# A change to a kernel

A Trainium2 kernel in Tile for eight cores. Each change is traced through the code before it is run; then its result is given, and at the end why.

## The inputs

From the reference program:

~~~python
kernel_name = 'mk_prb_d2_jaxref_r8_df7edb'
~~~

The reference program's inputs, by name, type and shape, before any split over the cores:

~~~text
L0_attn_hidden_states: bfloat16 [1, 2048, 256]
L0_attn_q_w: bfloat16 [256, 256]
L0_attn_q_b: bfloat16 [256]
L0_attn_k_w: bfloat16 [256, 256]
L0_attn_k_b: bfloat16 [256]
L0_attn_v_w: bfloat16 [256, 256]
L0_attn_v_b: bfloat16 [256]
L0_attn_o_w: bfloat16 [256, 256]
L0_attn_o_b: bfloat16 [256]
L0_ffn_w_gate: bfloat16 [256, 1024]
L0_ffn_w_up: bfloat16 [256, 1024]
L0_ffn_w_down: bfloat16 [1024, 256]
L1_attn_Wq: bfloat16 [256, 2048]
L1_attn_bq: bfloat16 [2048]
L1_attn_Wk: bfloat16 [256, 2048]
L1_attn_bk: bfloat16 [2048]
L1_attn_Wv: bfloat16 [256, 2048]
L1_attn_bv: bfloat16 [2048]
L1_attn_Wo: bfloat16 [2048, 256]
L1_attn_bo: bfloat16 [256]
L1_ffn_Wg: bfloat16 [16, 256]
L1_ffn_W1: bfloat16 [16, 176, 256]
L1_ffn_W3: bfloat16 [16, 176, 256]
L1_ffn_W2: bfloat16 [16, 256, 176]
L1_ffn_Ws1: bfloat16 [352, 256]
L1_ffn_Ws3: bfloat16 [352, 256]
L1_ffn_Ws2: bfloat16 [256, 352]
~~~

## The kernel

This version passes the check below.

~~~python
from contextlib import ExitStack
import numpy as np
import concourse.bass as bass
from concourse import mybir
from concourse.masks import make_identity
AF = mybir.ActivationFunctionType
ALU = mybir.AluOpType
AX = mybir.AxisListType
BF = mybir.dt.bfloat16
F32 = mybir.dt.float32
ALL8 = ("core_a", "core_b", "hbm")
GROUPS = [list(range(8))]
SHIFT = 16.0
R_MIN, R_MAX = 1e-28, 1e26
E_ = mybir.EngineType
SCALE = 1.0 / float(np.sqrt(np.float32(128)))
def input_shard_spec():
    return {
        "L0_attn_hidden_states": (None, ALL8, None),
        "L1_attn_Wk": (None, ALL8),
        "L1_attn_bk": (ALL8,),
        "L1_attn_Wv": (None, ALL8),
        "L1_attn_bv": (ALL8,),
        "L1_attn_Wo": (ALL8, None),
        "L1_ffn_W1": (ALL8, None, None),
        "L1_ffn_W3": (ALL8, None, None),
        "L1_ffn_W2": (ALL8, None, None),
    }
def kernel(tc, ins, outs):
    nc = tc.nc
    out = outs[0]
    ins = {n: h[tuple(slice(None) for _ in h.shape)] for n, h in ins.items()}
    PE = mybir.EngineType.PE
    def exchange(dst, src, **kw):
        red = "reduce" in kw
        with tc.collective(replica_groups=GROUPS, shared_outs=[dst], shared_ins=[src] if red else [], sems=1) as cc:
            (recv,) = cc.sems
            inc = cc.remote_dma_broadcast_einops(dst, src, remote_sem=recv, **kw)
            cc.wait_inc(recv, inc, acquire=[dst], acquire_for_writing=[src] if red else [])
    with (
        tc.sbuf_pool(name="w", bufs=1) as wp,
        tc.sbuf_pool(name="work", bufs=2) as wk,
        tc.sbuf_pool(name="pt", bufs=4) as ppt,
        tc.psum_pool(name="ps", bufs=3) as pss,
        tc.psum_pool(name="pa", bufs=2) as psa,
        ExitStack() as stk,
        tc.manual_schedule(engines={PE}),
    ):
        def S(dtype=F32):
            return pss.tile([128, 2, 512], F32, name="s", tag="s")
        def A(shape, dtype=F32):
            return psa.tile(shape, dtype, name="a", tag="a")
        def W(shape, dtype, name):
            return wp.tile(shape, dtype, name=name)
        l0cm = tc.sbuf_pool(name="l0", bufs=1)
        l0 = l0cm.__enter__()
        def L(shape, dtype, name, bufs=1):
            return l0.tile(shape, dtype, name=name, bufs=bufs)
        kvb = L([128, 768], BF, "kvb")
        nc.vector.memset(kvb[:], 0.0)
        idn = W([128, 128], BF, "idn")
        make_identity(nc, idn[:])
        nhalf = W([128, 2], F32, "nhalf")
        nc.vector.memset(nhalf[:], -0.5)
        warm = W([128, 2], F32, "warm")
        nc.scalar.activation(warm[:], nhalf[:], AF.Exp)
        x_sb = L([128, 2, 256], BF, "x_sb")
        wn = {}
        for n in ("k", "v", "q", "o"):
            wn[n] = L([128, 2, 256], BF, "wn" + n)
        def wload(e, n):
            e.dma_start(out=wn[n][:], in_=ins[f"L0_attn_{n}_w"].rearrange("(t p) d -> p t d", p=128))
        nc.sync.dma_start(out=x_sb[:], in_=ins["L0_attn_hidden_states"][0].rearrange("(t p) d -> p t d", p=128))
        wload(nc.scalar, "k")
        for i, n in enumerate(("k", "v")):
            nc.sync.dma_start(out=kvb[0:1, i * 256:(i + 1) * 256], in_=ins[f"L0_attn_{n}_b"].rearrange("(a c) -> a c", a=1))
        nc.sync.dma_start(out=kvb[0:1, 512:768], in_=ins["L0_attn_q_b"].rearrange("(a c) -> a c", a=1))
        zero = W([128, 512], BF, "zero")
        nc.vector.memset(zero[:], 0.0)
        wg = L([128, 2, 1024], BF, "wg")
        wu = L([128, 2, 1024], BF, "wu")
        nc.scalar.dma_start(out=wg[:], in_=ins["L0_ffn_w_gate"].rearrange("(k p) c -> p k c", p=128))
        wload(nc.sync, "v")
        wload(nc.sync, "q")
        nc.sync.dma_start(out=wu[:], in_=ins["L0_ffn_w_up"].rearrange("(k p) c -> p k c", p=128))
        brow = L([32, 128], BF, "brow")
        nc.vector.memset(brow[:], 0.0)
        nc.sync.dma_start(out=brow[2:18, :], in_=ins["L1_attn_bq"].rearrange("(c d) -> c d", d=128))
        nc.sync.dma_start(out=brow[18:20, :], in_=ins["L1_attn_bk"].rearrange("(c d) -> c d", d=128))
        nc.sync.dma_start(out=brow[20:22, :], in_=ins["L1_attn_bv"].rearrange("(c d) -> c d", d=128))
        wload(nc.sync, "o")
        wd = L([128, 2, 4, 256], BF, "wd")
        nc.sync.dma_start(out=wd[:], in_=ins["L0_ffn_w_down"].rearrange("(g p j) d -> p g j d", g=2, j=4))
        ob = L([128, 256], BF, "ob")
        nc.sync.dma_start(out=ob[:], in_=ins["L0_attn_o_b"].partition_broadcast(128))
        wgn = W([16, 256], BF, "wgn")
        nc.sync.dma_start(out=wgn[:], in_=ins["L1_ffn_Wg"])
        wq = W([128, 2, 2048], BF, "wq")
        nc.sync.dma_start(out=wq[:], in_=ins["L1_attn_Wq"].rearrange("(k p) c -> p k c", p=128))
        def rows352(name, src):
            t = W([128, 3, 256], BF, name)
            nc.sync.dma_start(out=t[:, 0:2, :], in_=src[0:256, :].rearrange("(t p) d -> p t d", p=128))
            nc.sync.dma_start(out=t[0:96, 2, :], in_=src[256:352, :])
            return t
        s1n = rows352("s1n", ins["L1_ffn_Ws1"])
        s3n = rows352("s3n", ins["L1_ffn_Ws3"])
        s2n = W([128, 2, 352], BF, "s2n")
        nc.sync.dma_start(out=s2n[:], in_=ins["L1_ffn_Ws2"].rearrange("(k p) i -> p k i", p=128))
        bo = W([128, 256], BF, "bo")
        nc.sync.dma_start(out=bo[:], in_=ins["L1_attn_bo"].partition_broadcast(128))
        wkk = W([128, 2, 256], BF, "wkk")
        wvv = W([128, 2, 256], BF, "wvv")
        nc.sync.dma_start(out=wkk[:], in_=ins["L1_attn_Wk"].rearrange("(k p) c -> p k c", p=128))
        nc.sync.dma_start(out=wvv[:], in_=ins["L1_attn_Wv"].rearrange("(k p) c -> p k c", p=128))
        e1n = rows352("e1n", ins["L1_ffn_W1"].rearrange("e i d -> (e i) d"))
        e3n = rows352("e3n", ins["L1_ffn_W3"].rearrange("e i d -> (e i) d"))
        e2n = W([128, 2, 2, 176], BF, "e2n")
        for k in range(2):
            nc.sync.dma_start(out=e2n[:, k], in_=ins["L1_ffn_W2"][:, k * 128:(k + 1) * 128, :].rearrange("e p i -> p e i"))
        wo = W([128, 2, 256], BF, "wo")
        nc.sync.dma_start(out=wo[:], in_=ins["L1_attn_Wo"].rearrange("(h p) d -> p h d", p=128))
        onesrow = L([128, 256], BF, "onesrow")
        nc.vector.memset(onesrow[:], 0.0)
        nc.vector.memset(onesrow[0:1, :], 1.0)
        v0 = L([128, 2, 16, 17], BF, "v0")
        nc.vector.memset(v0[:, :, :, 16:17], 1.0)
        vv = W([128, 16, 2, 129], BF, "vv")
        nc.vector.memset(vv[:, :, :, 128:129], 1.0)
        sel = L([16, 8, 16], BF, "sel")
        nc.gpsimd.memset(sel[:], 0.0)
        nc.gpsimd.affine_select(out=sel[:], in_=sel[:], pattern=[[0, 8], [-1, 16]], compare_op=ALU.not_equal, fill=1.0, base=0, channel_multiplier=1)
        bdm = L([128, 8], F32, "bdm")
        nc.gpsimd.memset(bdm[:], 1.0)
        nc.gpsimd.affine_select(out=bdm[:], in_=bdm[:], pattern=[[-16, 8]], compare_op=ALU.is_ge, fill=0.0, base=0, channel_multiplier=1)
        nc.gpsimd.affine_select(out=bdm[:], in_=bdm[:], pattern=[[16, 8]], compare_op=ALU.is_ge, fill=0.0, base=15, channel_multiplier=-1)
        def layernorm(src, t, hi, nm):
            st = W([128, 6], F32, f"{nm}st{t}")
            mv = W([128, 2], F32, f"{nm}mv{t}")
            ve = W([128, 1], F32, f"{nm}ve{t}")
            rs = W([128, 1], F32, f"{nm}rs{t}")
            nc.vector.bn_stats(st[:], src[:, t, :])
            nc.vector.bn_aggr(mv[:], st[:])
            nc.vector.tensor_scalar(ve[:], mv[:, 1:2], 1e-5, None, ALU.add)
            nc.gpsimd.tensor_tensor(rs[:], ve[:], nhalf[:, 0:1], ALU.pow)
            nc.vector.tensor_scalar(hi, src[:, t, :], mv[:, 0:1], rs[:], ALU.subtract, ALU.mult)
            def low(lo, e):
                xf = W([128, 256], F32, f"{nm}xf{t}")
                nc.vector.tensor_scalar(xf[:], src[:, t, :], mv[:, 0:1], rs[:], ALU.subtract, ALU.mult)
                e.tensor_tensor(lo, xf[:], hi, ALU.subtract)
            return low
        def busy(ap, n):
            for i in range(n):
                nc.tensor.matmul(ap, lhsT=idn[:], rhs=zero[:], start=True, stop=True)
        wu_ps = S()[:, 0, :]
        for i in range(8):
            nc.tensor.matmul(wu_ps, lhsT=zero[:, 0:128], rhs=zero[:, 0:512], start=(i == 0), stop=(i == 7))
        xn = L([128, 2, 2, 256], BF, "xn")
        lnx = [layernorm(x_sb, t, xn[:, t, 0, :], "ln0") for t in range(2)]
        wkvT = L([128, 2, 2, 256], BF, "wkvT")
        for m, n in enumerate(("k", "v")):
            tp = S()[:].bitcast(BF)[:, 0, 0:512].rearrange("p (k o) -> p k o", k=2)
            for k in range(2):
                for t in range(2):
                    nc.tensor.transpose(tp[:, k, t * 128:(t + 1) * 128], wn[n][:, t, k * 128:(k + 1) * 128], idn[:])
            nc.scalar.copy(wkvT[:, :, m, :], tp)
        xnT = L([128, 2, 2, 2, 128], BF, "xnT")
        for t in range(2):
            tp = A([128, 2, 128], BF)
            for k in range(2):
                nc.tensor.transpose(tp[:, k, :], xn[:, t, 0, k * 128:(k + 1) * 128], idn[:])
            nc.vector.tensor_copy(xnT[:, 0, t], tp[:])
        for t in range(2):
            lnx[t](xn[:, t, 1, :], nc.gpsimd)
        kvp = S()
        busy(kvp[:, 0, :], 3)
        for t in range(2):
            for k in range(2):
                nc.tensor.matmul(kvp[:, t, :], lhsT=xnT[:, 0, t, k, :], rhs=wkvT[:, k].rearrange("p a b -> p (a b)"), start=(k == 0), stop=False)
        tp = A([128, 2, 2, 128], BF)
        for t in range(2):
            for k in range(2):
                nc.tensor.transpose(tp[:, t, k, :], xn[:, t, 1, k * 128:(k + 1) * 128], idn[:])
        nc.vector.tensor_copy(xnT[:, 1], tp[:])
        for t in range(2):
            nc.tensor.matmul(kvp[:, t, :], lhsT=onesrow[:, 0:128], rhs=kvb[:, 0:512], start=False, stop=True)
        wqT = L([128, 2, 256], BF, "wqT")
        tp = A([128, 2, 256], BF)
        for k in range(2):
            for t in range(2):
                nc.tensor.transpose(tp[:, k, t * 128:(t + 1) * 128], wn["q"][:, t, k * 128:(k + 1) * 128], idn[:])
        nc.scalar.copy(wqT[:], tp[:])
        km = L([128, 2, 256], F32, "km")
        ke = L([128, 2, 256], F32, "ke")
        k0 = L([128, 2, 256], BF, "k0")
        for t in range(2):
            nc.vector.tensor_scalar(km[:, t], kvp[:, t, 0:256], 0.0, None, ALU.min)
            nc.scalar.activation(ke[:, t], km[:, t], AF.Exp)
            nc.vector.scalar_tensor_tensor(out=k0[:, t], in0=kvp[:, t, 0:256], scalar=0.0, in1=ke[:, t], op0=ALU.max, op1=ALU.add)
            nc.scalar.copy(v0[:, t, :, 0:16], kvp[:, t, 256:512].rearrange("p (h e) -> p h e", e=16))
        qp = A([128, 2, 256])
        for f in range(2):
            for k in range(2):
                nc.tensor.matmul(qp[:, f, :], lhsT=wqT[:, k, f * 128:(f + 1) * 128], rhs=xnT[:, 0, :, k, :], start=(k == 0), stop=False)
            nc.tensor.matmul(qp[:, f, :], lhsT=kvb[:, 512 + f * 128:512 + (f + 1) * 128], rhs=onesrow[:], start=False, stop=True)
        qm = L([128, 2, 256], F32, "qm")
        qe = L([128, 2, 256], F32, "qe")
        q0 = L([128, 2, 256], BF, "q0")
        nc.vector.tensor_scalar(qm[:], qp[:], 0.0, None, ALU.min)
        nc.scalar.activation(qe[:], qm[:], AF.Exp)
        nc.vector.scalar_tensor_tensor(out=q0[:], in0=qp[:], scalar=0.0, in1=qe[:], op0=ALU.max, op1=ALU.add)
        def gate_up(t, g, middle=lambda: None):
            gu = S()
            for i, wt in enumerate((wg, wu)):
                if i:
                    middle()
                for j in range(4):
                    for k in range(2):
                        for hl in range(2):
                            nc.tensor.matmul(gu[:, i, j * 128:(j + 1) * 128], lhsT=wt[:, k, g * 512 + j:(g + 1) * 512:4], rhs=xnT[:, hl, t, k, :], start=(k == 0 and hl == 0), stop=(k == 1 and hl == 1))
            return gu
        def sparsify(t, g, gu):
            sg = L([128, 4, 128], F32, "sg", 2)
            hh = L([128, 4, 128], F32, "hh", 2)
            hb = L([128, 4, 128], BF, "hb", 2)
            ab = L([128, 4, 128], F32, "ab", 2)
            lo = L([128, 2, 128], F32, "lo", 2)
            hi = L([128, 2, 128], F32, "hi", 2)
            ml = L([128, 128], F32, "ml", 2)
            t2 = L([128, 128], F32, "t2", 2)
            mk = L([128, 4, 128], BF, "mk", 2)
            hj = L([128, 4, 128], BF, f"hj{t}{g}")
            gv = gu[:].rearrange("p g (j c) -> p g j c", j=4)
            nc.scalar.activation(sg[:], gv[:, 0], AF.Silu)
            nc.vector.tensor_tensor(hh[:], sg[:], gv[:, 1], ALU.mult)
            nc.scalar.activation(ab[:], hh[:], AF.Abs)
            nc.scalar.copy(hb[:], hh[:])
            nc.vector.tensor_tensor(hi[:], ab[:, 0:2, :], ab[:, 2:4, :], ALU.max)
            nc.vector.tensor_tensor(lo[:], ab[:, 0:2, :], ab[:, 2:4, :], ALU.min)
            nc.vector.tensor_tensor(t2[:], hi[:, 0, :], hi[:, 1, :], ALU.min)
            nc.vector.tensor_tensor(ml[:], lo[:, 0, :], lo[:, 1, :], ALU.max)
            nc.vector.tensor_tensor(t2[:], t2[:], ml[:], ALU.max)
            nc.vector.tensor_tensor(mk[:], ab[:], t2[:].unsqueeze(1).to_broadcast([128, 4, 128]), ALU.is_ge)
            (nc.vector if t == 1 and g == 1 else nc.gpsimd).tensor_tensor(hj[:], mk[:], hb[:], ALU.mult)
            return hj
        hs = [[None, None], [None, None]]
        hs[0][0] = sparsify(0, 0, gate_up(0, 0))
        kva = L([16, 8, 272], BF, "kva")
        def kv_state():
            kv_ps = A([16, 16, 17])
            for h in range(16):
                for t in range(2):
                    nc.tensor.matmul(kv_ps[:, h, :], lhsT=k0[:, t, h * 16:(h + 1) * 16], rhs=v0[:, t, h, :], start=(t == 0), stop=(t == 1))
            kvs = L([16, 272], BF, "kvs")
            nc.scalar.copy(kvs[:], kv_ps[:].rearrange("p h e -> p (h e)"))
            exchange(kva[:], kvs[:], repeat="R p f -> S p R f")
        hs[0][1] = sparsify(0, 1, gate_up(0, 1, kv_state))
        xb = L([128, 2, 256], F32, "xb")
        for t in range(2):
            nc.gpsimd.tensor_tensor(xb[:, t, :], x_sb[:, t, :], ob[:], ALU.add)
        bdn = L([128, 2, 8, 17], BF, "bdn")
        def state():
            bd = A([128, 2, 136])
            for f in range(2):
                for r in range(8):
                    nc.tensor.matmul(bd[:, f, :], lhsT=sel[:].rearrange("p a b -> p (a b)"), rhs=kva[:, r, f * 136:(f + 1) * 136], start=(r == 0), stop=(r == 7))
            bds = L([128, 2, 8, 17], F32, "bds")
            nc.scalar.copy(bds[:], bd[:].rearrange("p f (h e) -> p f h e", e=17))
            nc.gpsimd.tensor_tensor(bdn[:], bds[:], bdm[:].unsqueeze(1).unsqueeze(3).to_broadcast([128, 2, 8, 17]), ALU.mult)
        hs[1][0] = sparsify(1, 0, gate_up(1, 0, state))
        woT = L([128, 2, 256], BF, "woT")
        tp = A([128, 2, 256], BF)
        for k in range(2):
            for t in range(2):
                nc.tensor.transpose(tp[:, k, t * 128:(t + 1) * 128], wn["o"][:, t, k * 128:(k + 1) * 128], idn[:])
        nc.scalar.copy(woT[:], tp[:])
        aT = L([128, 2, 2, 128], BF, "aT")
        ans = []
        def numer():
            for t in range(2):
                nz = A([128, 2, 8, 17])
                for f in range(2):
                    nc.tensor.matmul(nz[:, f].rearrange("p h e -> p (h e)"), lhsT=q0[:, f, t * 128:(t + 1) * 128], rhs=bdn[:, f].rearrange("p h e -> p (h e)"), start=True, stop=True)
                rz = L([128, 2, 8], F32, "rz", 2)
                an = L([128, 2, 8, 16], BF, f"an{t}")
                ans.append(an)
                nc.vector.tensor_scalar(rz[:], nz[:, :, :, 16], 1e-6, None, ALU.add)
                nc.vector.reciprocal(rz[:], rz[:])
                nc.vector.tensor_tensor(an[:], nz[:, :, :, 0:16], rz[:].unsqueeze(3).to_broadcast([128, 2, 8, 16]), ALU.mult)
        def aT_of(t):
            tp = A([128, 2, 128], BF)
            for f in range(2):
                nc.tensor.transpose(tp[:, f, :], ans[t][:, f].rearrange("p h e -> p (h e)"), idn[:])
            nc.scalar.copy(aT[:, t], tp[:])
        def rowsT(src, name, extra=0):
            dst = W([128, 2, 352], BF, name)
            sp = S()
            busy(sp[:, 1, :], extra)
            tp = sp[:].bitcast(BF)[:, 0, 0:768].rearrange("p (k i) -> p k i", k=2)
            for k in range(2):
                for t in range(3):
                    m = 128 if t < 2 else 96
                    nc.tensor.transpose(tp[:, k, t * 128:t * 128 + m], src[0:m, t, k * 128:(k + 1) * 128], idn[0:m, 0:m])
            (nc.scalar.copy if extra else nc.vector.tensor_copy)(dst[:], tp[:, :, 0:352])
            return dst
        def colsT(src, name):
            dst = W([128, 3, 256], BF, name)
            tp = S()[:].bitcast(BF)[:, 0, 0:768].rearrange("p (t d) -> p t d", t=3)
            for t in range(3):
                m = 128 if t < 2 else 96
                for k in range(2):
                    nc.tensor.transpose(tp[0:m, t, k * 128:(k + 1) * 128], src(k)[:, t * 128:t * 128 + m], idn[:])
            nc.vector.tensor_copy(dst[:, 0:2, :], tp[:, 0:2, :])
            nc.vector.tensor_copy(dst[0:96, 2, :], tp[0:96, 2, :])
            return dst
        gu11 = gate_up(1, 1, numer)
        hs[1][1] = sparsify(1, 1, gu11)
        aT_of(0)
        x1 = W([128, 2, 256], F32, "x1")
        xn1 = W([128, 2, 2, 256], BF, "xn1")
        res = W([128, 2, 256], F32, "res")
        xh = W([128, 2, 2, 128], BF, "xh")
        xl = W([128, 2, 2, 128], BF, "xl")
        xall = [W([128, 8, 2, 128], BF, f"xall{b}") for b in range(2)]
        lnx1 = []
        def finish0(t):
            acc = A([128, 256])
            for f in range(2):
                nc.tensor.matmul(acc[:], lhsT=aT[:, t, f, :], rhs=woT[:, f, :], start=(f == 0), stop=False)
            for g in range(2):
                for j in range(4):
                    nc.tensor.matmul(acc[:], lhsT=hs[t][g][:, j, :], rhs=wd[:, g, j, :], start=False, stop=(g == 1 and j == 3))
            nc.vector.tensor_tensor(x1[:, t, :], acc[:], xb[:, t, :], ALU.add)
            lnx1.append(layernorm(x1, t, xn1[:, t, 0, :], "ln1"))
        def finish1(t):
            tp = A([128, 2, 128], BF)
            for k in range(2):
                nc.tensor.transpose(tp[:, k, :], xn1[:, t, 0, k * 128:(k + 1) * 128], idn[:])
            nc.scalar.copy(xh[:, t], tp[:])
            exchange(xall[t][:].rearrange("p r k t -> p r (k t)"), xh[:, t].rearrange("p k t -> p (k t)"), repeat="R p f -> S p R f")
        qT = W([128, 2, 16, 128], BF, "qT")
        def qproj(h, c8s=(0, 1)):
            for c8 in c8s:
                qs = S()
                for ci in range(8):
                    c = c8 * 8 + ci
                    for k in range(2):
                        nc.tensor.matmul(qs[:, ci // 4, (ci % 4) * 128:(ci % 4 + 1) * 128], lhsT=wq[:, k, c * 128:(c + 1) * 128], rhs=xh[:, h, k, :], start=(k == 0), stop=(k == 1))
                for bi in range(2):
                    c = c8 * 8 + bi * 4
                    if bi == 0:
                        for ci in range(4):
                            nc.scalar.activation(qT[:, h, c + ci, :], qs[:, bi, ci * 128:(ci + 1) * 128], AF.Identity, bias=bT[:, 2 + c + ci:3 + c + ci])
                    else:
                        nc.vector.tensor_tensor(qT[:, h, c:c + 4, :], qs[:, bi, :].rearrange("p (c r) -> p c r", c=4), bT[:, 2 + c:6 + c].unsqueeze(2).to_broadcast([128, 4, 128]), ALU.add)
        aT_of(1)
        finish0(0)
        s1T = rowsT(s1n, "s1T", 4)
        s3T = rowsT(s3n, "s3T", 4)
        finish0(1)
        finish1(0)
        bT = W([128, 32], F32, "bT")
        tp = A([128, 32], BF)
        nc.tensor.transpose(tp[:], brow[:], idn[0:32, 0:32])
        nc.scalar.copy(bT[:], tp[:])
        qproj(0, (0,))
        finish1(1)
        qproj(0, (1,))
        qproj(1)
        for t in range(2):
            lnx1[t](xn1[:, t, 1, :], nc.gpsimd)
            nc.gpsimd.tensor_tensor(res[:, t, :], x1[:, t, :], bo[:], ALU.add)
        l0cm.__exit__(None, None, None)
        l1 = stk.enter_context(tc.sbuf_pool(name="l1", bufs=1, reuse_waits="tile"))
        def M(shape, dtype, name):
            return l1.tile(shape, dtype, name=name)
        kT = M([128, 2, 2, 8, 128], BF, "kT")
        hT = M([128, 3, 2, 8, 128], BF, "hT")
        def kproj(b, nb):
            ks = S()
            for h in range(2):
                for k in range(2):
                    nc.tensor.matmul(ks[:, h, :], lhsT=wkk[:, k, h * 128:(h + 1) * 128], rhs=xall[b][:, nb * 4:nb * 4 + 4, k, :], start=(k == 0), stop=(k == 1))
            for h in range(2):
                nc.vector.tensor_scalar(kT[:, h, b, nb * 4:nb * 4 + 4, :].rearrange("p r t -> p (r t)"), ks[:, h, :], bT[:, 18 + h:19 + h], None, ALU.add)
        def vproj(b, nb):
            vs = S()
            for ri in range(4):
                r = nb * 4 + ri
                o_ap = vs[:, ri // 2, (ri % 2) * 256:(ri % 2) * 256 + 256]
                for k in range(2):
                    nc.tensor.matmul(o_ap, lhsT=xall[b][:, r, k, :], rhs=wvv[:, k, :], start=(k == 0), stop=(k == 1))
            for a in range(2):
                (nc.scalar.copy if nb == 0 else nc.vector.tensor_copy)(vv[:, 8 * nb + 4 * a + b:8 * nb + 4 * a + 3 + b:2, :, 0:128], vs[:, a, :].rearrange("p (r h d) -> p r h d", r=2, h=2))
        for b in range(2):
            kproj(b, 0)
            vproj(b, 0)
        cmb = W([128, 2, 16], BF, "cmb")
        cbc = M([128, 3, 8, 2, 128], BF, "cbc")
        def route():
            tp = S()[:].bitcast(BF)[:, 0, 0:512].rearrange("p (t k m) -> p t k m", t=2, k=2)
            for t in range(2):
                for k in range(2):
                    nc.tensor.transpose(tp[:, t, k, :], xn1[:, t, 1, k * 128:(k + 1) * 128], idn[:])
            nc.vector.tensor_copy(xl[:], tp)
            tp = S()[:].bitcast(BF)[:, 0, 0:32].rearrange("p (k e) -> p k e", k=2)
            wgT = W([128, 2, 16], BF, "wgT")
            for k in range(2):
                nc.tensor.transpose(tp[:, k, :], wgn[:, k * 128:(k + 1) * 128], idn[0:16, 0:16])
            nc.vector.tensor_copy(wgT[:], tp)
            lg = S()[:, 0, 0:32].rearrange("p (t e) -> p t e", t=2)
            for t in range(2):
                for i, (src, k) in enumerate(((xh, 0), (xh, 1), (xl, 0), (xl, 1))):
                    nc.tensor.matmul(lg[:, t, :], lhsT=src[:, t, k, :], rhs=wgT[:, k, :], start=(i == 0), stop=(i == 3))
            nmx = W([128, 2], F32, "nmx")
            nc.vector.tensor_reduce(nmx[:], lg, AX.X, ALU.max, negate=True)
            sc = W([128, 2, 16], F32, "sc")
            ssum = W([128, 2], F32, "ssum")
            for t in range(2):
                nc.scalar.activation(sc[:, t, :], lg[:, t, :], AF.Exp, bias=nmx[:, t:t + 1], accum_out=ssum[:, t:t + 1])
            nc.vector.reciprocal(ssum[:], ssum[:])
            gs = W([128, 2, 8], F32, "gs")
            nc.vector.memset(gs[:], -1.0)
            m8 = W([128, 2, 8], F32, "m8")
            m8b = W([128, 2, 8], F32, "m8b")
            gm = W([128, 2, 4], F32, "gm")
            for t in range(2):
                nc.vector.tensor_scalar(sc[:, t, :], sc[:, t, :], ssum[:, t:t + 1], None, ALU.mult)
            nc.vector.tensor_reduce(gs[:, :, 0:4], sc[:].rearrange("p t (g e) -> p t g e", e=4), AX.X, ALU.max)
            for t in range(2):
                nc.vector.max(m8[:, t, :], gs[:, t, :])
                nc.vector.tensor_scalar(gm[:, t, :], gs[:, t, 0:4], m8[:, t, 1:2], None, ALU.is_ge)
            nc.vector.tensor_tensor(sc[:].rearrange("p t (g e) -> p (t g) e", e=4), sc[:].rearrange("p t (g e) -> p (t g) e", e=4), gm[:].rearrange("p t g -> p (t g)").unsqueeze(2).to_broadcast([128, 8, 4]), ALU.mult)
            for t in range(2):
                nc.vector.max(m8b[:, t, :], sc[:, t, :])
                nc.vector.scalar_tensor_tensor(out=cmb[:, t, :], in0=sc[:, t, :], scalar=m8b[:, t, 3:4], in1=sc[:, t, :], op0=ALU.is_ge, op1=ALU.mult)
        def combine():
            tp = S()[:].bitcast(BF)[0:16, 0, 0:256]
            for t in range(2):
                nc.tensor.transpose(tp[:, t * 128:(t + 1) * 128], cmb[:, t, :], idn[:])
            cT = W([16, 256], BF, "cT")
            nc.vector.tensor_copy(cT[:], tp)
            cdr = nc.dram_tensor("cdr", [2, 8, 256], BF)
            exchange(cdr[:], cT[:], rearrange="R (S a) f -> S a R f")
            def cload(p0, p1, it, e):
                nc.sync.dma_start(out=cbc[p0:p1, it].rearrange("p r b t -> p (r b t)"),
                                  in_=cdr[e].rearrange("r t -> (r t)").partition_broadcast(p1 - p0))
            cload(0, 128, 0, 0)
            cload(0, 48, 1, 0)
            cload(48, 128, 1, 1)
            cload(0, 96, 2, 1)
        hsh = W([128, 3, 256], BF, "hsh")
        def gated(o, g, u, m, n, scale):
            th = wk.tile([128, 512], F32, name="th")
            ga = wk.tile([128, 512], F32, name="ga")
            nc.scalar.activation(th[0:m, 0:n], g, AF.Tanh, scale=0.5)
            nc.vector.scalar_tensor_tensor(out=ga[0:m, 0:n], in0=th[0:m, 0:n], scalar=1.0, in1=g, op0=ALU.add, op1=ALU.mult)
            nc.vector.scalar_tensor_tensor(out=o, in0=ga[0:m, 0:n], scalar=scale, in1=u, op0=ALU.mult, op1=ALU.mult)
        def shared_up(it):
            m = 128 if it < 2 else 96
            sp = S()
            for bi, wt in enumerate((s1T, s3T)):
                for k in range(2):
                    nc.tensor.matmul(sp[0:m, bi, 0:256], lhsT=wt[:, k, it * 128:it * 128 + m], rhs=xh[:, :, k, :], start=(k == 0), stop=(k == 1))
            gated(hsh[0:m, it, :], sp[0:m, 0, 0:256], sp[0:m, 1, 0:256], m, 256, 0.5)
        def shared_down():
            sy = S()
            for t in range(2):
                for it in range(3):
                    m = 128 if it < 2 else 96
                    nc.tensor.matmul(sy[:, t, 0:256], lhsT=hsh[0:m, it, t * 128:(t + 1) * 128], rhs=tw["s2T"][0:m, it, :], start=(it == 0), stop=(it == 2))
            nc.vector.tensor_tensor(res[:], sy[:, :, 0:256], res[:], ALU.add)
        def moe_up(b, nb, it, late):
            m = 128 if it < 2 else 96
            gu = S()
            for bi, wt in enumerate((tw["e1T"], tw["e3T"])):
                for k in range(2):
                    nc.tensor.matmul(gu[0:m, bi, :], lhsT=wt[:, k, it * 128:it * 128 + m], rhs=xall[b][:, nb * 4:nb * 4 + 4, k, :], start=(k == 0), stop=(k == 1))
            hu = wk.tile([128, 512], BF, name="hu")
            if late:
                sgm = wk.tile([128, 512], BF, name="sgm")
                nc.scalar.activation(sgm[0:m], gu[0:m, 0, :], AF.Silu)
                nc.vector.tensor_tensor(hu[0:m], gu[0:m, 1, :], sgm[0:m], ALU.mult)
            else:
                gated(hu[0:m], gu[0:m, 0, :], gu[0:m, 1, :], m, 512, 0.5)
            nc.gpsimd.tensor_tensor(hT[0:m, it, b, nb * 4:nb * 4 + 4, :], hu[0:m].rearrange("p (r t) -> p r t", r=4), cbc[0:m, it, nb * 4:nb * 4 + 4, b, :], ALU.mult)
        o_sb = M([128, 16, 256], BF, "o_sb")
        rl = W([128, 4, 2, 2, 2], F32, "rl")
        units = []
        for B in range(4):
            for h in range(2):
                full = [(j, 0) for j in range(4 * B)]
                gl = []
                for i in range(0, len(full), 2):
                    gl.append([[(full[i][0], 0, 0)], [(full[i + 1][0], 0, 0)]])
                d = 4 * B
                gl.append([[(d, 0, 0)], [(d + 1, 1, 0), (d + 3, 3, 384)]])
                gl.append([[(d + 2, 2, 0)]])
                for gi, g in enumerate(gl):
                    units.append((B, h, g, gi == 0, gi == len(gl) - 1))
        def emit_s(u):
            B, h, g, _, _ = u
            s = S()
            n = 0
            for bi, segs in enumerate(g):
                for (j, q0_, off) in segs:
                    w = 512 - 128 * q0_
                    nc.tensor.matmul(s[:, bi, off:off + w], lhsT=kT[:, h, j % 2, j // 2, :],
                                     rhs=qT[:, h, :, 32 * B + 8 * q0_:32 * B + 32].rearrange("p c r -> p r c"), start=True, stop=True)
                    n = bi * 512 + off + w
            p = ppt.tile([128, 1024], BF, name="p")
            nc.scalar.activation(p[:, 0:n], s[:].rearrange("p a b -> p (a b)")[:, 0:n], AF.Exp, scale=SCALE, bias=-SHIFT)
            for bi, segs in enumerate(g):
                for (j, q0_, off) in segs:
                    if j >= 4 * B:
                        o0 = bi * 512 + off
                        nc.gpsimd.affine_select(out=p[:, o0:o0 + 128], in_=p[:, o0:o0 + 128], pattern=[[1, 128]], compare_op=ALU.is_ge, fill=0.0, base=0, channel_multiplier=-1)
            return p
        accs = {}
        def emit_av(u, p):
            B, h, g, first, last = u
            if first:
                accs["x"] = [A([128, 2, 129]), A([128, 2, 129])]
                accs["n"] = [0, 0]
            ac = accs["x"]
            total = 2 * (4 * B) + 3, 2 * (4 * B) + 7
            for bi, segs in enumerate(g):
                for (j, q0_, off) in segs:
                    for qi in range(q0_, 4):
                        o0 = bi * 512 + off + (qi - q0_) * 128
                        a = qi // 2
                        st = accs["n"][a] == 0
                        accs["n"][a] += 1
                        nc.tensor.matmul(ac[a][:, qi % 2, :], lhsT=p[:, o0:o0 + 128], rhs=vv[:, j, h, :], start=st, stop=(accs["n"][a] == total[a]), skip_group_check=True)
            if last:
                for a in range(2):
                    r_ = rl[:, B, h, a, :]
                    nc.vector.tensor_scalar(r_, ac[a][:, :, 128], 1e-30, None, ALU.max)
                    nc.vector.reciprocal(r_, r_)
                    nc.vector.tensor_tensor(o_sb[:, 4 * B + 2 * a:4 * B + 2 * a + 2, h * 128:(h + 1) * 128], ac[a][:, :, 0:128], r_.unsqueeze(2).to_broadcast([128, 2, 128]), ALU.mult)
        oT = M([128, 16, 2, 128], BF, "oT")
        def emit_ot(B):
            tp = S()
            tb = tp[:].bitcast(BF)[:, 0, :].rearrange("p (i h t) -> p i h t", i=4, h=2)
            for i in range(4):
                for h in range(2):
                    nc.tensor.transpose(tb[:, i, h, :], o_sb[:, 4 * B + i, h * 128:(h + 1) * 128], idn[:])
            for h in range(2):
                nc.vector.tensor_scalar(oT[:, 4 * B:4 * B + 4, h, :], tb[:, :, h, :], bT[:, 20 + h:21 + h], None, ALU.add)
        tw = {}
        def weights(*fs):
            def f():
                for n, g in fs:
                    tw[n] = g()
            return f
        fill = [lambda b=b, f=f: f(b, 1) for b in range(2) for f in (kproj, vproj)]
        fill.append(route)
        fill.append(weights(("s2T", lambda: colsT(lambda k: s2n[:, k, :], "s2T")), ("e1T", lambda: rowsT(e1n, "e1T")), ("e3T", lambda: rowsT(e3n, "e3T")),
                            ("e2T", lambda: colsT(lambda k: e2n[:, k].rearrange("p e i -> p (e i)"), "e2T"))))
        fill += [lambda it=it: shared_up(it) for it in range(3)]
        fill.append(combine)
        fill.append(shared_down)
        moes = [(b, nb, it) for b in range(2) for nb in range(2) for it in range(3)]
        fill += [lambda a=a, i=i: moe_up(*a, late=i >= len(moes) - 5) for i, a in enumerate(moes)]
        KEEP = 5
        n_fill = len(fill) - KEEP
        n_done = 0
        LOOK = 2
        pend = []
        done = []
        def step(i, v):
            nonlocal n_done
            want = (i + 1) * n_fill // len(units) + (1 if v[0][3] and i else 0)
            while n_done < min(want, n_fill):
                fill[n_done]()
                n_done += 1
            emit_av(*v)
            done.append(v[0])
            if len(done) > 2 and done[-3][4] and done[-3][1] == 1:
                emit_ot(done[-3][0])
        for i, u in enumerate(units):
            if u[0] == 2:
                while n_done < 4:
                    fill[n_done]()
                    n_done += 1
            pend.append((u, emit_s(u)))
            if len(pend) > LOOK:
                step(i - LOOK, pend.pop(0))
        while pend:
            step(len(units) - len(pend), pend.pop(0))
        def exact_attention():
            kidx = M([128, 2048], F32, "kidx")
            nc.gpsimd.iota(kidx[:].rearrange("p (b r t) -> p b r t", b=2, r=8), pattern=[[128, 2], [256, 8], [1, 128]], base=0, channel_multiplier=0, allow_small_or_imprecise_dtypes=True)
            qpos = M([128, 16], F32, "qpos")
            nc.gpsimd.iota(qpos[:], pattern=[[128, 16]], base=0, channel_multiplier=1, allow_small_or_imprecise_dtypes=True)
            qd = M([128, 8, 16], BF, "qd")
            qp1 = M([128, 1], F32, "qp1")
            sx = M([128, 2048], F32, "sx")
            px = M([128, 2048], BF, "px")
            pxT = M([128, 16, 128], BF, "pxT")
            nm = M([128, 1], F32, "nm")
            lx = M([128, 1], F32, "lx")
            ox = M([128, 128], BF, "ox")
            with tc.For_i(0, 16, 1) as i:
                nc.vector.tensor_copy(qp1[:], qpos[:, bass.ds(i, 1)])
                for h in range(2):
                    nc.vector.tensor_copy(qd[:], qT[:, h, :, bass.ds(i * 8, 8)].rearrange("p c r -> p r c"))
                    nc.vector.tensor_scalar(sx[:], kidx[:], qp1[:], -1e36, ALU.is_gt, ALU.mult)
                    for b in range(2):
                        s = S()
                        for nb in range(2):
                            nc.tensor.matmul(s[:, nb, :], lhsT=qd[:].rearrange("p r c -> p (r c)"), rhs=kT[:, h, b, nb * 4:nb * 4 + 4, :], start=True, stop=True)
                        sv = sx[:, b * 1024:(b + 1) * 1024]
                        nc.vector.tensor_tensor(sv, s[:].rearrange("p a c -> p (a c)"), sv, ALU.add)
                    nc.vector.tensor_reduce(nm[:], sx[:], AX.X, ALU.max)
                    nc.vector.tensor_scalar(nm[:], nm[:], -SCALE, None, ALU.mult)
                    nc.scalar.activation(px[:], sx[:], AF.Exp, scale=SCALE, bias=nm[:], accum_out=lx[:])
                    nc.vector.reciprocal(lx[:], lx[:])
                    o = A([128, 128])
                    for b in range(2):
                        tb = S()[:].bitcast(BF)[:, 0, :].rearrange("p (r t) -> p r t", r=8)
                        for r in range(8):
                            nc.tensor.transpose(tb[:, r, :], px[:, (b * 8 + r) * 128:(b * 8 + r + 1) * 128], idn[:])
                        nc.vector.tensor_copy(pxT[:, b * 8:b * 8 + 8, :], tb)
                    for j in range(16):
                        nc.tensor.matmul(o[:], lhsT=pxT[:, (j % 2) * 8 + j // 2, :], rhs=vv[:, j, h, 0:128], start=(j == 0), stop=(j == 15))
                    nc.vector.tensor_scalar(ox[:], o[:], lx[:], None, ALU.mult)
                    ot = A([128, 128], BF)
                    nc.tensor.transpose(ot[:], ox[:], idn[:])
                    nc.vector.tensor_scalar(oT[:, bass.ds(i, 1), h, :].rearrange("p a t -> p (a t)"), ot[:], bT[:, 20 + h:21 + h], None, ALU.add)
        rlf = rl[:].rearrange("p a b c d -> p (a b c d)")
        okt = W([128, 32], F32, "okt")
        okb = W([128, 33], BF, "okb")
        nc.vector.memset(okb[:, 32:33], 1.0)
        nc.vector.tensor_scalar(okt[:], rlf, R_MAX, None, ALU.is_le)
        nc.vector.scalar_tensor_tensor(out=okb[:, 0:32], in0=rlf, scalar=R_MIN, in1=okt[:], op0=ALU.is_ge, op1=ALU.mult)
        def flag():
            fl = A([1, 32])
            nc.tensor.matmul(fl[:], lhsT=okb[:, 32:33], rhs=okb[:, 0:32], start=True, stop=True)
            fs = W([1, 1], F32, "fs")
            nc.vector.tensor_reduce(fs[:], fl[:], AX.X, ALU.add)
            fi = W([1, 1], mybir.dt.int32, "fi")
            nc.vector.tensor_scalar(fi[:], fs[:], 4095.5, None, ALU.is_lt)
            return lambda: nc.values_load(fi[:], engines=[E_.PE, E_.DVE, E_.Activation, E_.Pool, E_.SP], min_val=0, max_val=1)
        while len(fill) - n_done > KEEP - 2:
            fill[n_done]()
            n_done += 1
        emit_ot(3)
        unsafe = flag()
        while n_done < len(fill):
            fill[n_done]()
            n_done += 1
        unsafe = unsafe()
        with tc.If(unsafe != 0, preferred_fallthrough_block=False):
            exact_attention()
        part = [M([128, 8, 256], BF, f"part{b}") for b in range(2)]
        got = [M([128, 8, 256], BF, f"got{b}") for b in range(2)]
        fin = [M([128, 8, 256], BF, f"fin{b}") for b in range(2)]
        fo = [W([128, 256], BF, f"fo{b}") for b in range(2)]
        def project(b, r2):
            fp = S()
            for ri in range(2):
                r = r2 * 2 + ri
                o_ap = fp[:, 0, ri * 256:(ri + 1) * 256]
                for it in range(3):
                    m = 128 if it < 2 else 96
                    nc.tensor.matmul(o_ap, lhsT=hT[0:m, it, b, r, :], rhs=tw["e2T"][0:m, it, :], start=(it == 0), stop=False)
                for h in range(2):
                    nc.tensor.matmul(o_ap, lhsT=oT[:, 2 * r + b, h, :], rhs=wo[:, h, :], start=False, stop=(h == 1))
            (nc.vector.tensor_copy if r2 % 2 else nc.scalar.copy)(part[b][:, r2 * 2:r2 * 2 + 2, :].rearrange("p r d -> p (r d)"), fp[:, 0, :])
        with tc.collective(replica_groups=GROUPS, shared_outs=[got[0][:], got[1][:], fin[0][:], fin[1][:]], sems=4) as cc, tc.manual_schedule(engines={E_.Pool}):
            def send(b):
                return cc.remote_dma_broadcast_einops(got[b][:], part[b][:], remote_sem=cc.sems[b], rearrange="R p S f -> S p R f")
            def total(b, inc):
                cc.wait_inc(cc.sems[b], inc, acquire=[got[b][:]])
                sm = A([128, 256])
                for r in range(8):
                    nc.tensor.matmul(sm[:], lhsT=idn[:], rhs=got[b][:, r, :], start=(r == 0), stop=(r == 7))
                nc.vector.tensor_tensor(fo[b][:], sm[:], res[:, b, :], ALU.add)
                return cc.remote_dma_broadcast_einops(fin[b][:], fo[b][:], remote_sem=cc.sems[2 + b], repeat="R p f -> S p R f")
            def store(b, inc):
                cc.wait_inc(cc.sems[2 + b], inc, acquire=[fin[b][:]])
                nc.sync.dma_start(out=out[0].rearrange("(r b p) d -> b p r d", b=2, p=128)[b], in_=fin[b][:])
            for r2 in range(4):
                project(0, r2)
            i0 = send(0)
            for r2 in range(4):
                project(1, r2)
                if r2 == 1:
                    g0 = total(0, i0)
            i1 = send(1)
            store(0, g0)
            keep = A([128, 512])
            for i in range(8):
                nc.tensor.matmul(keep[:], lhsT=idn[:], rhs=zero[:], start=(i == 0), stop=(i == 7))
            g1 = total(1, i1)
            store(1, g1)
~~~

## The check

Each version is built for the chip and then run in the instruction-level simulator with its race detector on. The run must end, and the outputs must be finite and agree with the reference within bounds. A version can fail by a data race, a semaphore race, a deadlock, NaN or inf, wrong values, a read of memory that it has not written, or a refusal by the build. The simulator fills memory that was never written with NaN and refuses most reads of bytes that still belong to an earlier tile. Tile gives a tile its slot at its first write; tiles of one tag take their slots in the order in which the code first writes them, while other ready work may be reordered; a deadlock over slots is found when the kernel is built. The race detector takes semaphore waits and drains, with what follows from them, as order. Queue order serves between TensorE's matmuls and transposes, except in the row-tile case below; on another engine it does not order a compute instruction's write after an earlier compute instruction's read, whatever the distance. It also counts as data races, when nothing orders them, two engines on one PSUM bank and 32-partition quadrant, reads included; two matmuls from different row tiles of one tiling mode into one bank and quadrant; and two Pool instructions in which different Q7 cores both read or both write the same 16 partitions, the cores being counted from each operand's start partition. A wait on an engine's compute instruction covers its earlier compute instructions. Most reads of SBUF or PSUM bytes last written under another tensor's name are refused, padding included.

## Change 1, to the kernel above

~~~diff
--- before.py
+++ after.py
@@ -234,7 +234,7 @@
             nc.vector.tensor_tensor(hh[:], sg[:], gv[:, 1], ALU.mult)
             nc.scalar.activation(ab[:], hh[:], AF.Abs)
             nc.scalar.copy(hb[:], hh[:])
-            nc.vector.tensor_tensor(hi[:], ab[:, 0:2, :], ab[:, 2:4, :], ALU.max)
+            nc.gpsimd.tensor_tensor(hi[:], hh[:, 0:2, :], hh[:, 2:4, :], ALU.abs_max)
             nc.vector.tensor_tensor(lo[:], ab[:, 0:2, :], ab[:, 2:4, :], ALU.min)
             nc.vector.tensor_tensor(t2[:], hi[:, 0, :], hi[:, 1, :], ALU.min)
             nc.vector.tensor_tensor(ml[:], lo[:, 0, :], lo[:, 1, :], ALU.max)
@@ -253,7 +253,8 @@
             kvs = L([16, 272], BF, "kvs")
             nc.scalar.copy(kvs[:], kv_ps[:].rearrange("p h e -> p (h e)"))
             exchange(kva[:], kvs[:], repeat="R p f -> S p R f")
-        hs[0][1] = sparsify(0, 1, gate_up(0, 1, kv_state))
+        hs[0][1] = sparsify(0, 1, gate_up(0, 1))
+        kv_state()
         xb = L([128, 2, 256], F32, "xb")
         for t in range(2):
             nc.gpsimd.tensor_tensor(xb[:, t, :], x_sb[:, t, :], ob[:], ALU.add)
@@ -266,7 +267,8 @@
             bds = L([128, 2, 8, 17], F32, "bds")
             nc.scalar.copy(bds[:], bd[:].rearrange("p f (h e) -> p f h e", e=17))
             nc.gpsimd.tensor_tensor(bdn[:], bds[:], bdm[:].unsqueeze(1).unsqueeze(3).to_broadcast([128, 2, 8, 17]), ALU.mult)
-        hs[1][0] = sparsify(1, 0, gate_up(1, 0, state))
+        hs[1][0] = sparsify(1, 0, gate_up(1, 0))
+        state()
         woT = L([128, 2, 256], BF, "woT")
         tp = A([128, 2, 256], BF)
         for k in range(2):
@@ -291,16 +293,14 @@
             for f in range(2):
                 nc.tensor.transpose(tp[:, f, :], ans[t][:, f].rearrange("p h e -> p (h e)"), idn[:])
             nc.scalar.copy(aT[:, t], tp[:])
-        def rowsT(src, name, extra=0):
+        def rowsT(src, name):
             dst = W([128, 2, 352], BF, name)
-            sp = S()
-            busy(sp[:, 1, :], extra)
-            tp = sp[:].bitcast(BF)[:, 0, 0:768].rearrange("p (k i) -> p k i", k=2)
+            tp = S()[:].bitcast(BF)[:, 0, 0:768].rearrange("p (k i) -> p k i", k=2)
             for k in range(2):
                 for t in range(3):
                     m = 128 if t < 2 else 96
                     nc.tensor.transpose(tp[:, k, t * 128:t * 128 + m], src[0:m, t, k * 128:(k + 1) * 128], idn[0:m, 0:m])
-            (nc.scalar.copy if extra else nc.vector.tensor_copy)(dst[:], tp[:, :, 0:352])
+            nc.scalar.copy(dst[:], tp[:, :, 0:352])
             return dst
         def colsT(src, name):
             dst = W([128, 3, 256], BF, name)
@@ -309,11 +309,14 @@
                 m = 128 if t < 2 else 96
                 for k in range(2):
                     nc.tensor.transpose(tp[0:m, t, k * 128:(k + 1) * 128], src(k)[:, t * 128:t * 128 + m], idn[:])
-            nc.vector.tensor_copy(dst[:, 0:2, :], tp[:, 0:2, :])
-            nc.vector.tensor_copy(dst[0:96, 2, :], tp[0:96, 2, :])
+            nc.scalar.copy(dst[:, 0:2, :], tp[:, 0:2, :])
+            nc.scalar.copy(dst[0:96, 2, :], tp[0:96, 2, :])
             return dst
-        gu11 = gate_up(1, 1, numer)
+        gu11 = gate_up(1, 1)
         hs[1][1] = sparsify(1, 1, gu11)
+        numer()
+        s1T = rowsT(s1n, "s1T")
+        s3T = rowsT(s3n, "s3T")
         aT_of(0)
         x1 = W([128, 2, 256], F32, "x1")
         xn1 = W([128, 2, 2, 256], BF, "xn1")
@@ -353,10 +356,13 @@
                     else:
                         nc.vector.tensor_tensor(qT[:, h, c:c + 4, :], qs[:, bi, :].rearrange("p (c r) -> p c r", c=4), bT[:, 2 + c:6 + c].unsqueeze(2).to_broadcast([128, 4, 128]), ALU.add)
         aT_of(1)
+        tw = {}
+        tw["e1T"] = rowsT(e1n, "e1T")
         finish0(0)
-        s1T = rowsT(s1n, "s1T", 4)
-        s3T = rowsT(s3n, "s3T", 4)
+        tw["e3T"] = rowsT(e3n, "e3T")
+        tw["s2T"] = colsT(lambda k: s2n[:, k, :], "s2T")
         finish0(1)
+        tw["e2T"] = colsT(lambda k: e2n[:, k].rearrange("p e i -> p (e i)"), "e2T")
         finish1(0)
         bT = W([128, 32], F32, "bT")
         tp = A([128, 32], BF)
@@ -546,16 +552,8 @@
                     nc.tensor.transpose(tb[:, i, h, :], o_sb[:, 4 * B + i, h * 128:(h + 1) * 128], idn[:])
             for h in range(2):
                 nc.vector.tensor_scalar(oT[:, 4 * B:4 * B + 4, h, :], tb[:, :, h, :], bT[:, 20 + h:21 + h], None, ALU.add)
-        tw = {}
-        def weights(*fs):
-            def f():
-                for n, g in fs:
-                    tw[n] = g()
-            return f
         fill = [lambda b=b, f=f: f(b, 1) for b in range(2) for f in (kproj, vproj)]
         fill.append(route)
-        fill.append(weights(("s2T", lambda: colsT(lambda k: s2n[:, k, :], "s2T")), ("e1T", lambda: rowsT(e1n, "e1T")), ("e3T", lambda: rowsT(e3n, "e3T")),
-                            ("e2T", lambda: colsT(lambda k: e2n[:, k].rearrange("p e i -> p (e i)"), "e2T"))))
         fill += [lambda it=it: shared_up(it) for it in range(3)]
         fill.append(combine)
         fill.append(shared_down)
~~~

### Trace

1. Hunks, in order.
 - Hunk 1: in `sparsify`, `hi` is now written by Pool from `hh` with `ALU.abs_max`, instead of by DVE from `ab`. Tags `hi` and `hh`, two slots each.
 - Hunks 2 and 3: `kv_state()` and `state()` run after `gate_up(0,1)` and `gate_up(1,0)` instead of in their middle. Tag "a": `kv_ps`, `bd`.
 - Hunk 4: `rowsT` loses `extra` and `busy`, and its copy goes to ACT. Hunk 5: `colsT` copies go to ACT. `numer()` follows `sparsify(1,1)`. `s1T` and `s3T` are built before `aT_of(0)`. Tags "s" and "a".
 - Hunk 6: `tw` is made early; e1T, e3T, s2T and e2T are built among `finish0` and `finish1`.
 - Hunk 7: the `weights` entry leaves `fill`, and the old `tw = {}` goes.

2. Hunk 1, legality. `nc.gpsimd.tensor_tensor(hi[:], hh[:, 0:2, :], hh[:, 2:4, :], ALU.abs_max)` has two fp32 SBUF inputs and an fp32 SBUF output. Pool may not touch PSUM, and `hh` and `hi` are `L` tiles in SBUF. Shapes are [128,2,128] three times. Pool already runs `tensor_tensor` with `pow` in `layernorm`, which shows non-trivial ops there, but not this one. The Trainium skill does not list `abs_max`, so its acceptance on Pool stays a small open risk.

3. Hunk 1, values. Does `hi` still equal max(|a|,|b|)? By its name the op takes the larger magnitude. `ab` is `AF.Abs` of the same fp32 `hh`. Abs sits at the 1-ULP budget in the Trainium skill's ScalarE page and only clears a sign bit, so both routes should give the same bits. That matters because `mk` tests `ab >= t2`. With magnitudes a,b,c,d, `hi`=(max(a,c),max(b,d)) and `lo`=(min(a,c),min(b,d)), and `t2`=max(min of hi, max of lo) is the second largest, as before. If the op took the magnitude of one input only, the mask would change; the printed lines do not define it, and the name argues against that.

4. Hunk 1, ordering. `hh` is written by DVE, read by ACT (`ab`, `hb`) and now by Pool. `hi` goes from Pool to DVE (`lo` does not touch it; `t2` reads it). Every one of these is a tracked tile access, so semaphores are inserted. On Pool, the neighbours are `hj`, `xb`, `bdn` and the LN low parts, all starting at partition 0; core k keeps partitions 16k to 16k+15 in each, so no two cores share a group. `hj` reads `mk`, which DVE writes after `t2`, so the Pool write of `hi` precedes it through DVE.

5. Could the two-slot tags make a cycle? Calls are (0,0), (0,1), (1,0), (1,1). The third `hi` waits for `t2`'s min in call one; the third `hh` waits for `ab`, `hb` and the Pool read in call one. All of those depend only on call one's `gu`. No edge points forward.

6. Hunks 2 and 3. The PE queue is in code order under `manual_schedule`. Tag "a" first writes: `qp`, `kv_ps`, `bd`, woT's `tp`, nz0, nz1, aT0, aT1, acc0, acc1, and so on. The tiles take the two slots in that order, which is also PE order. `kv_ps` needs `qp` and the tile before it released. `qp` is read by `qm` and the `q0` op, which need nothing later from PE. `bd` waits for `kva`, received by an exchange issued after `kvs`, itself an ACT copy of `kv_ps`. Every core issues the exchanges in the same order: kva, xall0, xall1, cdr. Each `middle` argument defaults to `lambda: None`, so `gate_up` still runs.

7. Hunks 4 and 5, names. `numer` and `rowsT` are defined above the call lines. `numer()` fills `ans` before `aT_of(0)` reads `ans[0]`. It reads `bdn`, written in `state()` before it. `nz` needs slots freed by `bds` and `woT`, both ACT copies of earlier tiles. Nothing in `sparsify(1,1)` is a PE instruction, so placing `numer` after it adds no PE edge.

8. Tag "s" order: gu00, gu01, gu10, gu11, s1, s3, e1, e3, s2, e2, then `qproj`. Three slots: gu11 waits for the `hh` multiply of gu00; s1 for gu01; s3 for gu10; e1 for gu11; e3 for the s1 copy on ACT; e2 for the e1 copy. Those copies depend only on transposes already ahead on PE. First, middle and last trips all wait backwards.

9. `rowsT` data. The view is bank 0, 768 bf16 = 1536 bytes, under 2 KiB. k=0 fills columns 0:352 (0:128, 128:256, 256:352) and k=1 fills 384:736. The copy reads 0:352 of each k, so nothing unwritten is read. All transpose runs have even length and start on 4-byte boundaries, as the Trainium skill's PSUM page asks of 2-byte transposes. `src[0:96, 2]` matches the 96 rows loaded.

10. `colsT`: for t=2, only rows 0:96 are written, and the second copy reads `tp[0:96, 2, :]`. ACT may read bf16 from PSUM; the destination is SBUF. Copies from one engine of one tile, with PE done, raise no bank conflict: the next writer of the slot waits for release.

11. Hunk 6. `e1n`, `e3n`, `s2n` and `e2n` are loaded by `nc.sync.dma_start` lines well above, with no dependence on later work. Tile tracks the reads. The destinations come from `W` with the same names and shapes as before, so the pool does not grow. They are not in `l0`, so its exit does not touch them. `finish0(1)` and `finish1(0)` use tag "a" in unchanged order.

12. Hunk 7, counts. `fill` shrinks from 23 to 22: 4 projections, route, 3 shared_up, combine, shared_down, 12 moes. `KEEP`=5 gives n_fill=17. Units: 2·(2+4+6+8)=40. At i=0 want is 0, at i=20 it is 21·17//40=8 (plus one at a first unit), at i=39 exactly 17. Indices 17 to 21 are moes 7 to 11, exactly `late`.

13. Does any reader come before its filler? `kproj` and `vproj` at nb=1 are forced by `if u[0] == 2` before the first B=2 scores; B<2 uses j≤7, which nb=0 covers. `route` (4) precedes `combine` (8), which precedes moe (10 on). `shared_up` 5 to 7 precede `shared_down` 9. `tw` keys all exist by then, and the closures find the one early `tw`. `combine` still precedes the first `cbc` read. After the loop, two fills run, then `emit_ot(3)`, `flag`, and three more, making 22.

14. Removed `busy` calls wrote bank 1 of `sp` and nobody read it.

15. Weighing. No slot cycle, no unwritten read and no unordered access was found. The riskiest new access is Pool's `abs_max` read of `hh`, closed by the tile dependency on the DVE line writing `hh` and by the magnitudes matching `ab`. What is left is whether that op is accepted and defined as named on Pool. The forecast is a pass.

Verdict before the run: it passes the check (chance of passing: 84 in 100).

### Result

The version was refused by the build.

~~~text
AssertionError: tensor_tensor on nc.gpsimd: abs_max with in0 dt.float32, in1 dt.float32 and out dt.float32 has no Pool-engine datapath: with a floating-point out the Pool engine runs only pow, or add, subtract and mult on floating-point inputs (neuron-cc: NCC_IBIR766 "the Pool engine only supports pow/add/subtract/mult for float TensorTensor", or NCC_IXCG966 / NCC_IXCG083 when in0 is a 32- or 64-bit integer); use nc.vector.tensor_tensor
~~~

## Trying a fix

The message refuses a `tensor_tensor` on `nc.gpsimd` with `abs_max`, whose in0, in1 and out are all float32. For a floating-point output a Pool `tensor_tensor` runs only pow, or add, subtract and mult on floating-point inputs. Change 1 brings in just one such line, the write of `hi` in `sparsify`, where `hh` and `hi` are both `F32`. Step 2 left this acceptance open as a small risk, and its comparison with `pow` in `layernorm` proves nothing for another op. The other printed Pool `tensor_tensor` lines use pow, add, subtract or mult. A repair has to supply an engine that runs the maximum of magnitudes. Moving the line to `nc.vector`, as the message advises, keeps `hi` computed straight from `hh`, so it still needs no `ab`; no single op that the message allows for a float `tensor_tensor` on Pool gives a maximum.

~~~diff
--- before.py
+++ after.py
@@ -235,5 +235,5 @@
             nc.scalar.activation(ab[:], hh[:], AF.Abs)
             nc.scalar.copy(hb[:], hh[:])
-            nc.gpsimd.tensor_tensor(hi[:], hh[:, 0:2, :], hh[:, 2:4, :], ALU.abs_max)
+            nc.vector.tensor_tensor(hi[:], hh[:, 0:2, :], hh[:, 2:4, :], ALU.abs_max)
             nc.vector.tensor_tensor(lo[:], ab[:, 0:2, :], ab[:, 2:4, :], ALU.min)
             nc.vector.tensor_tensor(t2[:], hi[:, 0, :], hi[:, 1, :], ALU.min)
~~~

The Pool restriction no longer applies, since the line runs on VectorE with both inputs starting at partition 0. If `abs_max` takes the larger magnitude, `hi` has the same bits as before and the mask holds. Tile orders the read of `hh` and the reuse of its two slots. No tile or space is added. The risks are another meaning of `abs_max`, and a fault in the reordered PE work that the refusal hid; both look small. Chance of passing: 87 in 100.

The patched version stopped with an error in the simulator.

~~~text
concourse.bass_interp.WorkerFailure: Worker process crashed during simulation: 1 (exit code 1), 2 (exit code 1), 3 (exit code 1), 4 (exit code 1), 5 (exit code 1), 6 (exit code 1), 7 (exit code 1), 8 (exit code 1)
Worker 1 raised NotImplementedError: DVE TensorTensor wait:S[DVE_88]>=30 out=[dt.float32@hi_339_set:[[256, 128], [1, 256]]] in=[dt.float32@hh_335_set:[[512, 128], [1, 256]], dt.float32@hh_335_set+256:[[512, 128], [1, 256]]] op=AluOpType.abs_max  update:S[DVE_88]++1 layer=timed_kernel: abs_max has no VectorE implementation on trn2 (neuron-cc rejects it); use GpSimd
(The other workers' errors are in this exception's `raised`, and on stderr.)
~~~

### A second try, on top of the first

The first try named the refused line correctly, but its patch fell short: it changed the engine and kept the op. The build now passes, and the simulator stops at the same line, a DVE TensorTensor that writes `hi` from two halves of `hh` 256 elements apart, with `abs_max`. The message says that VectorE has no implementation of it on trn2. Its advice to use GpSimd is closed here, since the first message refused that op on Pool for float32. So the op itself is at fault, on both engines. A repair has to supply the maximum of two magnitudes from supported ops. `ab` already holds `AF.Abs` of `hh` and is still needed by `lo` and `mk`, so `ALU.max` of its halves on `nc.vector` gives it. Only this line returns to its form before change 1; the reordered transposes and callbacks stay.

~~~diff
--- before.py
+++ after.py
@@ -235,5 +235,5 @@
             nc.scalar.activation(ab[:], hh[:], AF.Abs)
             nc.scalar.copy(hb[:], hh[:])
-            nc.vector.tensor_tensor(hi[:], hh[:, 0:2, :], hh[:, 2:4, :], ALU.abs_max)
+            nc.vector.tensor_tensor(hi[:], ab[:, 0:2, :], ab[:, 2:4, :], ALU.max)
             nc.vector.tensor_tensor(lo[:], ab[:, 0:2, :], ab[:, 2:4, :], ALU.min)
             nc.vector.tensor_tensor(t2[:], hi[:, 0, :], hi[:, 1, :], ALU.min)
~~~

The line is the one that passed in the kernel before change 1, so op, engine and values are known good, and `mk` compares `ab` with a threshold made of the same bits. No tile, count or space changes. The remaining risk is a fault in the moved `numer`, `state`, `rowsT` and `colsT` work, which no run has reached to the end; steps 6 to 13 find backward waits only, so it weighs little. Chance of passing: 91 in 100.

The patched version passed the check.

The pass confirms that `ALU.max` on `ab` cures the fault, and that the moved callbacks, transposes and ACT copies pass together; no run tested a hunk alone, and the patched version was not run on a chip. It gives up hunk 1 whole: `hi` goes back to VectorE and again waits for `ab`. No other printed line uses `abs_max`. The first try's belief that `nc.vector` "keeps `hi` computed straight from `hh`" was refuted.

## Why change 1 failed

One rule, known from the first message, decides change 1: with a floating-point output a Pool `tensor_tensor` runs only `pow`, or `add`, `subtract` and `mult` on floating-point inputs. The second message gives the rule that stopped the first try: `abs_max` has no VectorE implementation on trn2. Before the change `nc.scalar.activation` with `AF.Abs` made the magnitudes, and VectorE needed only `ALU.max` for `hi`. Shapes, partitions and ordering play no part.

On a chip. The build refuses this version, so no program exists and nothing reaches a chip.

The trace in hindsight. Step 2 went wrong. It quoted the right line, checked memory and shapes, then took comfort from `pow`: "which shows non-trivial ops there, but not this one". Legality of the op itself was left as "a small open risk" and carried to step 15 unresolved. The printed code held a hint, though not a proof: every float `tensor_tensor` on `nc.gpsimd` outside the changed line is `pow`, `add`, `subtract` or `mult`, while every `max`, `min` and `is_ge` `tensor_tensor` in `sparsify` goes to `nc.vector`.

Step 3's reading of `abs_max` rested on the name alone; no run computed its values, on Pool or on VectorE. The counts of step 12 hold. Step 6 asks too much for `kv_ps`: with two slots it does not need both `qp` and the tile before it released; this does not change the outcome. The patched version bears out the forecast for hunks 2 to 7 taken together.

To carry over. When a change moves a float `tensor_tensor` to `nc.gpsimd`, check the op against what Pool accepts for a floating-point output (`pow`, or `add`, `subtract` and `mult` on float inputs) before its values or ordering; another unusual op running there, such as `pow`, does not vouch for it. If the op is refused, check that the next engine has it too before moving the line there.
